# A change to a kernel

A Trainium2 kernel in Tile. Each change is traced through the code before it is run; then its result is given, and at the end why.

## The inputs

From the reference program:

~~~python
kernel_name = 'mk_adj_preln_d2_adj_256_8bd7a6'
def setup_inputs(seed: int = 0):
    np.random.seed(seed)
    _w = jnp.asarray
    def _rec_inputs():
        import jax
        import jax.numpy as jnp
        _gk = jax.random.key(seed)
        x = -0.0002928 + 1 * jax.random.normal(jax.random.fold_in(_gk, 1), (16, 1024, 256), jnp.float32)
        _a = jax.random.bernoulli(jax.random.fold_in(_gk, 2), 0.00390625, (1024, 1024))
        _a = jnp.logical_or(_a, jnp.swapaxes(_a, -1, -2))
        _a = jnp.logical_or(_a, jnp.eye(1024, dtype=bool))
        _af = _a.astype(jnp.float32)
        _af = _af * jax.random.uniform(jax.random.fold_in(_gk, 3), (1024, 1024), jnp.float32, 0.05, 5.06092)
        adj = _af
        return x, adj
    x, adj = _rec_inputs()
    def _L0_gnn_setup():
        import jax, jax.numpy as jnp
        import numpy as np
        HEADS = 4
        key = jax.random.key(seed)
        k1, k2, k3 = jax.random.split(key, 3)
        B, N, C = (16, 1024, 256)
        x = jax.random.normal(k1, (B, N, C), dtype=jnp.float32)
        para = jnp.ones((1, C, 32, 32), dtype=jnp.float32)
        adj = jax.random.normal(k2, (N, N), dtype=jnp.float32)
        kv_w = jax.random.normal(k3, (C, 2 * C), dtype=jnp.float32) * 0.02
        return {'x': x, 'para': para, 'adj': adj, 'kv_w': kv_w}
    _L0_gnn_all = _L0_gnn_setup()
    _L0_gnn_in = {k: v for k, v in _L0_gnn_all.items() if k in ('para', 'kv_w', )}
    del _L0_gnn_all
    def _L1_gnn_setup():
        import jax, jax.numpy as jnp
        import numpy as np
        EPS = 1e-05
        def _batchnorm(x, gamma, beta):
            mu = jnp.mean(x, axis=0)
            var = jnp.var(x, axis=0)
            return (x - mu) * jax.lax.rsqrt(var + EPS) * gamma + beta
        key = jax.random.key(seed)
        ks = jax.random.split(key, 4)
        b, n, d, h, o = (32, 2048, 256, 512, 256)
        features = jax.random.normal(ks[0], (b, n, d), dtype=jnp.float32)
        A = jax.random.uniform(ks[1], (n, n), dtype=jnp.float32)
        lim1 = float(np.sqrt(6.0 / (d + h)))
        W1 = jax.random.uniform(ks[2], (h, d), minval=-lim1, maxval=lim1, dtype=jnp.float32)
        b1 = jnp.zeros((h,), jnp.float32)
        lim2 = float(np.sqrt(6.0 / (h + o)))
        W2 = jax.random.uniform(ks[3], (o, h), minval=-lim2, maxval=lim2, dtype=jnp.float32)
        b2 = jnp.zeros((o,), jnp.float32)
        g1 = jnp.ones((h,), jnp.float32)
        be1 = jnp.zeros((h,), jnp.float32)
        g2 = jnp.ones((o,), jnp.float32)
        be2 = jnp.zeros((o,), jnp.float32)
        return {'features': features, 'A': A, 'W1': W1, 'b1': b1, 'g1': g1, 'be1': be1, 'W2': W2, 'b2': b2, 'g2': g2, 'be2': be2}
    _L1_gnn_all = _L1_gnn_setup()
    _L1_gnn_in = {k: v for k, v in _L1_gnn_all.items() if k in ('W1', 'b1', 'g1', 'be1', 'W2', 'b2', 'g2', 'be2', )}
    del _L1_gnn_all
    return {
        "x": x,
        "adj": adj,
        "L0_gnn_para": _L0_gnn_in["para"],
        "L0_gnn_kv_w": _L0_gnn_in["kv_w"],
        "L1_gnn_W1": _L1_gnn_in["W1"],
        "L1_gnn_b1": _L1_gnn_in["b1"],
        "L1_gnn_g1": _L1_gnn_in["g1"],
        "L1_gnn_be1": _L1_gnn_in["be1"],
        "L1_gnn_W2": _L1_gnn_in["W2"],
        "L1_gnn_b2": _L1_gnn_in["b2"],
        "L1_gnn_g2": _L1_gnn_in["g2"],
        "L1_gnn_be2": _L1_gnn_in["be2"],
    }
~~~

## The kernel

This version passes the check below.

~~~python
import math
from contextlib import ExitStack
import concourse.bass as bass
import concourse.tile as tile
from concourse import mybir
from concourse._compat import with_exitstack
from concourse.masks import make_identity
F32 = mybir.dt.float32
AF = mybir.ActivationFunctionType
ALU = mybir.AluOpType
AX = mybir.AxisListType
PSUM = bass.MemoryType.PSUM
DRAM = bass.MemoryType.DRAM
P = 128
HEADS = 4
EPS = 1e-5
@with_exitstack
def gnn_two_layers_kernel(
    ctx: ExitStack,
    tc: tile.TileContext,
    x: bass.AP,
    adj: bass.AP,
    adj_t: bass.AP,
    para: bass.AP,
    kv_w: bass.AP,
    w1_t: bass.AP,
    w2_t: bass.AP,
    vecs: bass.AP,
    out: bass.AP,
):
    nc = tc.nc
    B, N, C = x.shape
    H1 = w1_t.shape[1]
    NT = N // P
    CC = C // P
    HC = H1 // P
    HD = C // HEADS
    FB = 512
    NH = N // FB
    TH = 2
    NP = NT // TH
    HW = P // 2
    NG = NT // 2
    SCALE = (1.0 + 1e-06) / (math.sqrt(HD) + 1e-06)
    const = ctx.enter_context(tc.tile_pool(name="const", bufs=1))
    dram = ctx.enter_context(tc.tile_pool(name="dram", bufs=1, space=DRAM))
    ident = const.tile([P, P], F32, name="ident")
    make_identity(nc, ident)
    neg_half = const.tile([P, NT], F32, name="neg_half")
    nc.gpsimd.memset(neg_half, -0.5)
    vec = const.tile([P, 18], F32, name="vec")
    nc.sync.dma_start(out=vec, in_=vecs)
    b1, g1, be1 = (vec[:, i * HC : (i + 1) * HC] for i in range(3))
    b2, g2, be2 = (vec[:, 3 * HC + i * CC : 3 * HC + (i + 1) * CC] for i in range(3))
    stats1 = const.tile([P, HC, B * NH, 6], F32, name="stats1")
    stats2 = const.tile([P, CC, B * NH, 6], F32, name="stats2")
    x1_d = [dram.tile([P, NT, C], F32, name=f"x1_d{b}") for b in range(B)]
    aht_d = dram.tile([NH, NP, P, TH, FB], F32, name="aht_d")
    y1_d = [dram.tile([P, HC, FB], F32, name=f"y1_d{i}") for i in range(B * NH)]
    UNITS = B * CC * NH
    seen = const.tile([P, UNITS, FB // P, 2], F32, name="seen")
    ones = const.tile([P, 1], F32, name="ones")
    nc.gpsimd.memset(ones, 1.0)
    def rsqrt(dst, src, add, tmp):
        nc.gpsimd.tensor_scalar_add(tmp, src, add)
        nc.gpsimd.tensor_tensor(dst, tmp, neg_half[:, : dst.shape[1]], op=ALU.pow)
    def layers(shifted):
        kind = "s" if shifted else "f"
        st = ExitStack()
        big = st.enter_context(tc.tile_pool(name=f"big_{kind}", bufs=1))
        p1 = st.enter_context(tc.tile_pool(name=f"p1_{kind}", bufs=1))
        p2 = st.enter_context(tc.tile_pool(name=f"p2_{kind}", bufs=2))
        p3 = st.enter_context(tc.tile_pool(name=f"p3_{kind}", bufs=3))
        p4 = st.enter_context(tc.tile_pool(name=f"p4_{kind}", bufs=4))
        p5 = st.enter_context(tc.tile_pool(name=f"p5_{kind}", bufs=5))
        ps_sc = st.enter_context(tc.tile_pool(name=f"ps_sc_{kind}", bufs=2, space=PSUM))
        ps_o = st.enter_context(tc.tile_pool(name=f"ps_o_{kind}", bufs=1, space=PSUM))
        ps_t = st.enter_context(tc.tile_pool(name=f"ps_t_{kind}", bufs=1, space=PSUM))
        ps_mm = st.enter_context(tc.tile_pool(name=f"ps_mm_{kind}", bufs=2, space=PSUM))
        xs, hs, hts, ats, qs, ks, vs = {}, {}, {}, {}, {}, {}, {}
        csums, cbcs, weighted = {}, {}, {}
        complete = set()
        def bank(name):
            return ps_mm.tile([P, FB], F32, tag="mm", name=name)
        def product(dst, left, right, start, stop):
            for e in range(2):
                r = slice(e * HW, (e + 1) * HW)
                nc.tensor.matmul(dst[r], left[:, r], right, start=start, stop=stop)
        def load_x(b):
            xs[b] = p3.tile([P, NT, C], F32, tag="x", name=f"x_{b}")
            for half in range(2):
                t = slice(half * NT // 2, (half + 1) * NT // 2)
                nc.sync.dma_start(
                    out=xs[b][:, t], in_=x[b].rearrange("(t p) c -> p t c", p=P)[:, t]
                )
        def load_adj(q, th, name):
            t = p4.tile([P, TH, FB], F32, tag="adj", name=name)
            nc.sync.dma_start(
                out=t,
                in_=adj[th * TH * P : (th + 1) * TH * P, q * FB : (q + 1) * FB].rearrange(
                    "(t p) m -> p t m", p=P
                ),
            )
            return t
        load_x(0)
        kvw = big.tile([P, CC, 2 * C], F32, name="kvw")
        nc.sync.dma_start(out=kvw, in_=kv_w.rearrange("(k p) j -> p k j", p=P))
        para_sb = big.tile([P, CC, N], F32, name="para_sb")
        nc.sync.dma_start(out=para_sb, in_=para.rearrange("(k p) n -> p k n", p=P))
        w1 = big.tile([P, CC, H1], F32, name="w1")
        rows = big.tile([P, NH, NT], F32, name="rows")
        def broadcast_row(dst, col, name):
            for g in range(NT // 4):
                cb = p2.tile([P, 4, P], F32, tag="cb", name=f"cb_{name}_{g}")
                nc.vector.tensor_copy(
                    cb, col[:, 4 * g : 4 * g + 4].unsqueeze(2).to_broadcast([P, 4, P])
                )
                pt = bank(f"cbp_{name}_{g}")
                for j in range(4):
                    nc.tensor.transpose(pt[:, j * P : (j + 1) * P], cb[:, j, :], ident)
                nc.scalar.copy(dst[:, g * FB : (g + 1) * FB], pt)
                yield 0.5
        def load_adj_t(t, name):
            tile_ = p4.tile([P, N], F32, tag="adj", name=f"{name}_{t}")
            nc.sync.dma_start(out=tile_, in_=adj_t[t * P : (t + 1) * P, :])
            return tile_
        deg_sm = big.tile([P, 6, NT], F32, name="deg")
        row, diag, col, deg, tmp_deg, dinv = (deg_sm[:, i, :] for i in range(6))
        def degrees():
            nc.sync.dma_start(out=w1, in_=w1_t.rearrange("(k p) j -> p k j", p=P))
            nc.vector.tensor_reduce(row, rows.rearrange("p q t -> p t q"), AX.X, ALU.add)
            for t in range(NT):
                a = load_adj_t(t, "at1")
                db = p2.tile([P, P], F32, tag="cb", name=f"db_{t}")
                nc.vector.tensor_mul(db, a[:, t * P : (t + 1) * P], ident)
                nc.vector.tensor_reduce(diag[:, t : t + 1], db, AX.X, ALU.add)
                nc.vector.tensor_reduce(col[:, t : t + 1], a, AX.X, ALU.add)
                yield 0.0
            nc.vector.tensor_add(deg, col, row)
            nc.vector.tensor_sub(deg, deg, diag)
            rsqrt(dinv, deg, 1.0, tmp_deg)
            yield 0.0
        def graph():
            dbc = p1.tile([P, N], F32, tag="cbc", name="dbc")
            yield from broadcast_row(dbc, dinv, "deg")
            for t in range(NT):
                a = load_adj_t(t, "at2")
                blk = a[:, t * P : (t + 1) * P]
                nc.vector.tensor_add(blk, blk, ident)
                nc.vector.scalar_tensor_tensor(
                    a, a, dinv[:, t : t + 1], dbc, op0=ALU.mult, op1=ALU.mult
                )
                for g in range(NH):
                    nc.gpsimd.dma_start(
                        out=aht_d[g, t // TH, :, t % TH, :], in_=a[:, g * FB : (g + 1) * FB]
                    )
                yield 0.0
        def norm_relu(b, first):
            tag = "a" if first else "b"
            src = xs[b]
            st6 = p2.tile([P, NT, 6], F32, tag="st6", name=f"st6_{tag}_{b}")
            mv = p2.tile([P, NT, 2], F32, tag="mv", name=f"mv_{tag}_{b}")
            sm = p2.tile([P, 3, NT], F32, tag="lnsm", name=f"lnsm_{tag}_{b}")
            if first:
                csums[b] = p2.tile([P, NT], F32, tag="csum", name=f"csum_{b}")
            h = p2.tile([P, NT, C], F32, tag="h", name=f"h_{tag}_{b}")
            hs[tag, b] = h
            for half in range(2):
                ts = range(half * NT // 2, (half + 1) * NT // 2)
                sl = slice(ts[0], ts[-1] + 1)
                rstd, shift, tmp = (sm[:, i, sl] for i in range(3))
                for t in ts:
                    nc.vector.bn_stats(st6[:, t, :], src[:, t, :])
                    nc.vector.bn_aggr(mv[:, t, :], st6[:, t, :])
                rsqrt(rstd, mv[:, sl, 1], EPS, tmp)
                nc.vector.scalar_tensor_tensor(
                    shift, mv[:, sl, 0], -1.0, rstd, op0=ALU.mult, op1=ALU.mult
                )
                for t in ts:
                    nc.scalar.activation(
                        h[:, t, :],
                        src[:, t, :],
                        AF.Relu,
                        bias=sm[:, 1, t : t + 1],
                        scale=sm[:, 0, t : t + 1],
                        accum_out=csums[b][:, t : t + 1] if first else None,
                    )
                yield 0.0
        def transposed(b):
            h = hs["a", b]
            hts[b] = []
            for k in range(CC):
                ht = p3.tile([P, N], F32, tag="ht", name=f"ht_{b}_{k}")
                hts[b].append(ht)
                for g in range(NH):
                    pt = bank(f"htp_{b}_{k}_{g}")
                    for j in range(FB // P):
                        t = g * (FB // P) + j
                        nc.tensor.transpose(
                            pt[:, j * P : (j + 1) * P], h[:, t, k * P : (k + 1) * P], ident
                        )
                    copy = nc.scalar.copy if g else nc.vector.tensor_copy
                    copy(ht[:, g * FB : (g + 1) * FB], pt)
                    yield 0.5
        def weights(b, upto):
            csum, cbc = csums[b], cbcs[b]
            made = weighted.setdefault(b, [])
            while len(made) <= min(upto, NH * NP - 1):
                q, th = divmod(len(made), NP)
                a = load_adj(q, th, f"adj_{b}_{q}_{th}")
                w = p3.tile([P, TH, FB], F32, tag="w", name=f"w_{b}_{q}_{th}")
                if b == 0:
                    nc.vector.tensor_reduce(
                        rows[:, q, th * TH : (th + 1) * TH], a, AX.X, ALU.add
                    )
                for t in range(TH):
                    nc.scalar.activation(
                        w[:, t, :],
                        cbc[:, q * FB : (q + 1) * FB],
                        AF.Abs,
                        bias=csum[:, th * TH + t : th * TH + t + 1],
                        scale=-1.0,
                    )
                nc.scalar.activation(w, w, AF.Tanh, scale=-0.5 / C)
                nc.vector.scalar_tensor_tensor(w, w, 1.0, a, op0=ALU.add, op1=ALU.mult)
                made.append(w)
        def differences(b):
            cbcs[b] = p1.tile([P, N], F32, tag="cbc", name=f"cbc_{b}")
            yield from broadcast_row(cbcs[b], csums[b], f"c{b}")
            weights(b, 2)
        def queries(b):
            h = hs["a", b]
            qs[b] = [p4.tile([P, N], F32, tag="q", name=f"q_{b}_{k}") for k in range(CC)]
            for q in range(NH):
                cols = slice(q * FB, (q + 1) * FB)
                pgs = [bank(f"pg_{b}_{q}_{k}") for k in range(CC)]
                for th in range(NP):
                    i = q * NP + th
                    weights(b, i + 2)
                    for k in range(CC):
                        for j in range(TH):
                            t = th * TH + j
                            product(
                                pgs[k],
                                h[:, t, k * P : (k + 1) * P],
                                weighted[b][i][:, j, :],
                                t == 0,
                                t == NT - 1,
                            )
                        if th == NP - 1:
                            dst = qs[b][k][:, cols]
                            nc.vector.tensor_mul(dst, pgs[k], para_sb[:, k, cols])
                            nc.scalar.activation(dst, dst, AF.Relu, scale=SCALE)
                        yield 1.71
        def keys_values(b):
            ht = hts[b]
            ks[b] = [p4.tile([P, N], F32, tag="k", name=f"k_{b}_{k}") for k in range(CC)]
            for j in range(CC):
                for g in range(NH):
                    cols = slice(g * FB, (g + 1) * FB)
                    pk = bank(f"pk_{b}_{j}_{g}")
                    for k in range(CC):
                        product(
                            pk, kvw[:, k, j * P : (j + 1) * P], ht[k][:, cols], k == 0, k == CC - 1
                        )
                    nc.scalar.copy(ks[b][j][:, cols], pk)
                    yield 1.71
            vs[b] = [p4.tile([P, NT, P], F32, tag="v", name=f"v_{b}_{k}") for k in range(CC)]
            for g in range(NT // 2):
                pv = bank(f"pv_{b}_{g}").rearrange("p (j c) -> p j c", j=2)
                for j in range(2):
                    t = 2 * g + j
                    for k in range(CC):
                        product(
                            pv[:, j, :],
                            ht[k][:, t * P : (t + 1) * P],
                            kvw[:, k, C : 2 * C],
                            k == 0,
                            k == CC - 1,
                        )
                for k in range(CC):
                    nc.vector.tensor_copy(
                        vs[b][k][:, 2 * g : 2 * g + 2, :], pv[:, :, k * P : (k + 1) * P]
                    )
                yield 1.71
        def aggregate(b):
            h = hs["b", b]
            pieces = []
            def load(upto):
                while len(pieces) <= min(upto, NH * NP - 1):
                    g, th = divmod(len(pieces), NP)
                    a = p4.tile([P, TH, FB], F32, tag="adj", name=f"aht_{b}_{g}_{th}")
                    nc.sync.dma_start(out=a, in_=aht_d[g, th])
                    pieces.append(a)
            ats[b] = []
            for g in range(NH):
                at = p3.tile([P, CC, FB], F32, tag="ht", name=f"at_{b}_{g}")
                ats[b].append(at)
                pas = [bank(f"pa_{b}_{g}_{k}") for k in range(CC)]
                for th in range(NP):
                    i = g * NP + th
                    load(i + 2)
                    for k in range(CC):
                        for j in range(TH):
                            t = th * TH + j
                            product(
                                pas[k],
                                h[:, t, k * P : (k + 1) * P],
                                pieces[i][:, j, :],
                                t == 0,
                                t == NT - 1,
                            )
                        if th == NP - 1:
                            nc.vector.tensor_copy(at[:, k, :], pas[k])
                        yield 1.71
        def hidden(b):
            at = ats[b]
            parts = [(g, j) for g in range(NH) for j in range(HC)]
            if b == B - 1:
                parts.sort(key=lambda part: part[1])
            for g, j in parts:
                i = b * NH + g
                py = bank(f"py_{i}_{j}")
                for k in range(CC):
                    product(
                        py, w1[:, k, j * P : (j + 1) * P], at[g][:, k, :], k == 0, k == CC - 1
                    )
                y = p2.tile([P, FB], F32, tag="y", name=f"y_{i}_{j}")
                nc.scalar.activation(y, py, AF.Identity, bias=b1[:, j : j + 1])
                nc.vector.bn_stats(stats1[:, j, i, :], y)
                nc.gpsimd.dma_start(out=y1_d[i][:, j, :], in_=y)
                yield 1.71
        def normed(b):
            halves = norm_relu(b, False)
            for half in range(2):
                while (b, half) not in complete:
                    yield 0.1
                yield from halves if half else [next(halves)]
            nc.gpsimd.dma_start(out=x1_d[b], in_=xs[b])
        def load_and_norm(b):
            load_x(b)
            yield 0.0
            yield from norm_relu(b, True)
        def weave(main, *sides):
            side = (piece for part in sides for piece in part)
            for cost in main:
                yield cost + next(side, 0.0)
            yield from side
        def background(b):
            nothing = iter(())
            more = b + 1 < B
            if b == 0:
                yield from weave(queries(1), degrees())
                yield from weave(keys_values(1), graph())
                yield from load_and_norm(2)
            else:
                if more:
                    yield from weave(queries(b + 1), normed(b - 1))
                    yield from keys_values(b + 1)
                else:
                    yield from normed(b - 1)
                yield from weave(
                    aggregate(b - 1), load_and_norm(b + 2) if b + 2 < B else nothing
                )
            products = hidden(b - 1) if b > 0 else nothing
            for _ in range(HC):
                if b > 0:
                    yield next(products)
            if b + 2 < B:
                yield from differences(b + 2)
                yield from transposed(b + 2)
            yield from products
        def run(*parts):
            for part in parts:
                for _ in part:
                    pass
        def shifted_attention(b):
            for hd in range(HEADS):
                k, e = divmod(hd, 2)
                r = slice(e * HD, (e + 1) * HD)
                for t in range(NT):
                    name = f"{b}_{hd}_{t}"
                    sc = ps_sc.tile([P, N], F32, tag="sc", name=f"sc_{name}")
                    for g in range(NH):
                        nc.tensor.matmul(
                            sc[:, g * FB : (g + 1) * FB],
                            qs[b][k][r, t * P : (t + 1) * P],
                            ks[b][k][r, g * FB : (g + 1) * FB],
                            start=True,
                            stop=True,
                        )
                    sm = p2.tile([P, 3], F32, tag="smx", name=f"smx_{name}")
                    nc.vector.tensor_reduce(sm[:, 0:1], sc, AX.X, ALU.max, negate=True)
                    pr = p5.tile([P, N], F32, tag="p", name=f"p_{name}")
                    nc.scalar.activation(
                        pr, sc, AF.Exp, bias=sm[:, 0:1], accum_out=sm[:, 1:2]
                    )
                    nc.vector.reciprocal(sm[:, 2:3], sm[:, 1:2])
                    pt = p5.tile([P, N], F32, tag="p", name=f"pt_{name}")
                    for g in range(NH):
                        tp = bank(f"tp_{name}_{g}")
                        for j in range(FB // P):
                            m = g * (FB // P) + j
                            nc.tensor.transpose(
                                tp[:, j * P : (j + 1) * P], pr[:, m * P : (m + 1) * P], ident
                            )
                        nc.scalar.copy(pt[:, g * FB : (g + 1) * FB], tp)
                    po = bank(f"po_{name}")
                    for m in range(NT):
                        nc.tensor.matmul(
                            po[:, :HD],
                            pt[:, m * P : (m + 1) * P],
                            vs[b][k][:, m, r],
                            start=(m == 0),
                            stop=(m == NT - 1),
                        )
                    dst = xs[b][:, t, hd * HD : (hd + 1) * HD]
                    nc.vector.scalar_tensor_tensor(
                        dst, po[:, :HD], sm[:, 2:3], dst, op0=ALU.mult, op1=ALU.add
                    )
        def scores(b, k, f, g):
            made = []
            for m in (2 * g, 2 * g + 1):
                sc = ps_sc.tile([P, 2, FB], F32, tag="sc", name=f"sc_{b}_{k}_{f}_{m}")
                for e in range(2):
                    r = slice(e * HD, (e + 1) * HD)
                    nc.tensor.matmul(
                        sc[:, e, :],
                        ks[b][k][r, m * P : (m + 1) * P],
                        qs[b][k][r, f * FB : (f + 1) * FB],
                        start=True,
                        stop=True,
                    )
                pr = p5.tile([P, 2, FB], F32, tag="p", name=f"p_{b}_{k}_{f}_{m}")
                nc.scalar.activation(pr, sc, AF.Exp)
                made.append(pr)
            return made
        class Unit:
            def __init__(self, b, k, f):
                self.at = (b, k, f)
                self.name = f"{b}_{k}_{f}"
                self.acc = None
            def add(self, pr):
                if self.acc is None:
                    self.acc = p2.tile([P, 2, FB], F32, tag="acc", name=f"acc_{self.name}")
                    self.held = pr
                elif self.held is not None:
                    nc.vector.tensor_add(self.acc, self.held, pr)
                    self.held = None
                else:
                    nc.vector.tensor_add(self.acc, self.acc, pr)
            def values(self, g, prs):
                b, k, f = self.at
                if g == 0:
                    self.o = ps_o.tile([P, FB], F32, tag="o", name=f"o_{self.name}")
                for i, pr in enumerate(prs):
                    m = 2 * g + i
                    for e in range(2):
                        r = slice(e * HD, (e + 1) * HD)
                        nc.tensor.matmul(
                            self.o[r, :],
                            vs[b][k][:, m, r],
                            pr[:, e, :],
                            start=(m == 0),
                            stop=(m == NT - 1),
                        )
                if g == NG - 1:
                    self.os = p2.tile([P, FB], F32, tag="os", name=f"os_{self.name}")
                    nc.scalar.copy(self.os, self.o)
            def finish(self):
                b, k, f = self.at
                J = FB // P
                sums = ps_o.tile([P, J, 2], F32, tag="o", name=f"sums_{self.name}")
                for j in range(J):
                    for e in range(2):
                        nc.tensor.matmul(
                            sums[:, j, e : e + 1],
                            self.acc[:, e, j * P : (j + 1) * P],
                            ones,
                            start=True,
                            stop=True,
                        )
                inv = seen[:, (b * CC + k) * NH + f]
                nc.vector.reciprocal(inv, sums)
                pt = ps_t.tile([P, FB], F32, tag="ot", name=f"ot_{self.name}")
                for j in range(J):
                    nc.tensor.transpose(
                        pt[:, j * P : (j + 1) * P], self.os[:, j * P : (j + 1) * P], ident
                    )
                nc.vector.tensor_mul(
                    self.os.rearrange("p (j e c) -> p j e c", e=2, c=HD),
                    pt.rearrange("p (j e c) -> p j e c", e=2, c=HD),
                    inv.unsqueeze(3).to_broadcast([P, J, 2, HD]),
                )
                dst = xs[b][:, f * J : (f + 1) * J, k * P : (k + 1) * P]
                nc.vector.tensor_add(dst, self.os.rearrange("p (j c) -> p j c", c=P), dst)
                if k == CC - 1:
                    complete.add((b, f))
        def attention():
            units = [Unit(b, k, f) for b in range(B) for k in range(CC) for f in range(NH)]
            steps = [(u, g) for u in units for g in range(NG)]
            per_graph = CC * NH * NG
            before = ended = None
            bg, done, total = iter(()), 0.0, 0.0
            for s in range(len(steps) + 2):
                adds = []
                if s < len(steps):
                    unit, g = steps[s]
                    b = unit.at[0]
                    if s % per_graph == 0:
                        run(bg)
                        bg, done = background(b), 0.0
                        total = 41.0 * (b + 1 < B) + 41.0 * (b > 0) + 3.0 * (b + 2 < B)
                        total -= 12.0 * (b == B - 1)
                    made = scores(*unit.at, g)
                    adds = list(made)
                    due = total * (s % per_graph + 1) / per_graph
                else:
                    due += 3.0
                if ended is not None:
                    ended.finish()
                    if (B - 1, ended.at[2]) in complete:
                        yield
                ended = None
                if before is not None:
                    (last, g_last), prs = before
                    last.values(g_last, prs)
                    if g_last == NG - 1:
                        ended = last
                while done < due:
                    cost = next(bg, None)
                    if adds:
                        unit.add(adds.pop(0))
                    if cost is None:
                        break
                    done += cost
                for pr in adds:
                    unit.add(pr)
                before = (steps[s], made) if s < len(steps) else None
            run(bg)
        with st:
            if shifted:
                for b in range(B):
                    if b == 0:
                        run(norm_relu(0, True))
                    else:
                        run(load_and_norm(b))
                    run(differences(b), transposed(b), queries(b))
                    if b == 0:
                        run(degrees(), graph())
                    run(keys_values(b))
                    shifted_attention(b)
                    complete.update((b, half) for half in range(2))
                    run(normed(b), aggregate(b), hidden(b))
            else:
                with tc.manual_schedule(engines={mybir.EngineType.PE}):
                    run(norm_relu(0, True), differences(0), transposed(0), keys_values(0))
                    run(weave(queries(0), load_and_norm(1)), differences(1), transposed(1))
                    end = normed(B - 1)
                    for _ in attention():
                        next(end)
                    run(end, aggregate(B - 1), hidden(B - 1))
    def second(kind, midway=None):
        st = ExitStack()
        wp = st.enter_context(tc.tile_pool(name=f"wp_{kind}", bufs=1))
        yp = st.enter_context(tc.tile_pool(name=f"yp_{kind}", bufs=1))
        xp = st.enter_context(tc.tile_pool(name=f"xp_{kind}", bufs=5))
        io = st.enter_context(tc.tile_pool(name=f"io_{kind}", bufs=3))
        ps = st.enter_context(tc.tile_pool(name=f"ps_{kind}", bufs=4, space=PSUM))
        def affine(stats, gamma, beta, n, name):
            mv = wp.tile([P, n, 2], F32, name=f"mv_{name}")
            sm = wp.tile([P, 4, n], F32, name=f"sm_{name}")
            for j in range(n):
                nc.vector.bn_aggr(mv[:, j, :], stats[:, j].rearrange("p a s -> p (a s)"))
            s, sh, rstd, tmp = (sm[:, i, :] for i in range(4))
            rsqrt(rstd, mv[:, :, 1], EPS, tmp)
            nc.vector.tensor_mul(s, rstd, gamma)
            nc.vector.tensor_mul(sh, mv[:, :, 0], s)
            nc.vector.tensor_sub(sh, beta, sh)
            return s, sh
        xos = []
        def load_x1():
            b = len(xos)
            pool, tag = (xp, "xo") if b % 8 < 5 else (io, "yin")
            xo = pool.tile([P, NT, C], F32, tag=tag, name=f"xo_{kind}_{b}")
            nc.sync.dma_start(out=xo, in_=x1_d[b])
            xos.append(xo)
        with st:
            w2 = wp.tile([P, HC, C], F32, name="w2")
            nc.sync.dma_start(out=w2, in_=w2_t.rearrange("(k p) c -> p k c", p=P))
            s1, sh1 = affine(stats1, g1, be1, HC, "1")
            y2 = [yp.tile([P, CC, N], F32, name=f"y2_{kind}_{b}") for b in range(B)]
            for i in range(B * NH):
                b, g = divmod(i, NH)
                y = io.tile([P, HC, FB], F32, tag="yin", name=f"yin_{kind}_{i}")
                nc.sync.dma_start(out=y, in_=y1_d[i])
                for j in range(HC):
                    nc.scalar.activation(
                        y[:, j, :],
                        y[:, j, :],
                        AF.Relu,
                        bias=sh1[:, j : j + 1],
                        scale=s1[:, j : j + 1],
                    )
                for k in range(CC):
                    pz = ps.tile([P, FB], F32, tag="pz", name=f"pz_{kind}_{i}_{k}")
                    for j in range(HC):
                        nc.tensor.matmul(
                            pz,
                            w2[:, j, k * P : (k + 1) * P],
                            y[:, j, :],
                            start=(j == 0),
                            stop=(j == HC - 1),
                        )
                    dst = y2[b][:, k, g * FB : (g + 1) * FB]
                    nc.vector.tensor_scalar_add(dst, pz, b2[:, k : k + 1])
                    nc.vector.bn_stats(stats2[:, k, i, :], dst)
                if i % 4 == 3 and len(xos) < 5:
                    load_x1()
                if i == B * NH // 2 and midway is not None:
                    midway(ps.tile([P, FB], F32, tag="pz", name=f"good_{kind}")[:, 0:1])
            s2, sh2 = affine(stats2, g2, be2, CC, "2")
            for b in range(B):
                while len(xos) < min(b + 8, B):
                    load_x1()
                xo = xos[b]
                for k in range(CC):
                    nc.scalar.activation(
                        y2[b][:, k, :],
                        y2[b][:, k, :],
                        AF.Identity,
                        bias=sh2[:, k : k + 1],
                        scale=s2[:, k : k + 1],
                    )
                for g in range(NT // 2):
                    pt = ps.tile([P, 2, C], F32, tag="pz", name=f"pt_{kind}_{b}_{g}")
                    for j in range(2):
                        t = 2 * g + j
                        for k in range(CC):
                            nc.tensor.transpose(
                                pt[:, j, k * P : (k + 1) * P],
                                y2[b][:, k, t * P : (t + 1) * P],
                                ident,
                            )
                    dst = xo[:, 2 * g : 2 * g + 2, :]
                    nc.vector.tensor_add(dst, pt, dst)
                nc.gpsimd.dma_start(out=out[b].rearrange("(t p) c -> p t c", p=P), in_=xo)
    fp = ctx.enter_context(tc.tile_pool(name="fp", bufs=1))
    bad = fp.tile([1, 1], mybir.dt.int32, name="bad")
    def flag(good):
        ext = fp.tile([P, 4], F32, name="ext")
        flat = seen.rearrange("p u j e -> p (u j e)")
        nc.vector.tensor_reduce(ext[:, 0:1], flat, AX.X, ALU.max)
        nc.vector.tensor_reduce(ext[:, 1:2], flat, AX.X, ALU.min)
        nc.vector.tensor_scalar(ext[:, 0:1], ext[:, 0:1], 1e25, None, op0=ALU.is_le)
        nc.vector.tensor_scalar(ext[:, 1:2], ext[:, 1:2], 1e-30, None, op0=ALU.is_ge)
        nc.vector.tensor_mul(ext[:, 2:3], ext[:, 0:1], ext[:, 1:2])
        nc.tensor.matmul(good[0:1, :], ext[:, 2:3], ones, start=True, stop=True)
        nc.vector.tensor_scalar(bad, good[0:1, :], -1.0, float(P), op0=ALU.mult, op1=ALU.add)
    layers(False)
    second("f", flag)
    again = nc.values_load(bad[0:1, 0:1], min_val=0, max_val=P)
    with tc.If(again > 0):
        layers(True)
        second("s")
def kernel(**inputs):
    import numpy as _np
    import concourse.bacc as _bacc
    from concourse.bass_utils import run_bass_kernel_spmd as _run
    a = {k: _np.asarray(v) for k, v in inputs.items()}
    B, N, C = a["x"].shape
    def columns(v):
        return v.reshape(-1, P).T
    arrays = {
        "x": a["x"],
        "adj": a["adj"],
        "adj_t": a["adj"].T,
        "para": a["L0_gnn_para"].reshape(C, N),
        "kv_w": a["L0_gnn_kv_w"],
        "w1_t": a["L1_gnn_W1"].T,
        "w2_t": a["L1_gnn_W2"].T,
        "vecs": _np.concatenate(
            [columns(a["L1_gnn_" + n]) for n in ("b1", "g1", "be1", "b2", "g2", "be2")], axis=1
        ),
    }
    arrays = {f"in_{k}_dram": _np.ascontiguousarray(v) for k, v in arrays.items()}
    nc = _bacc.Bacc("TRN2", target_bir_lowering=False, num_devices=1)
    args = [
        nc.dram_tensor(k, v.shape, mybir.dt.from_np(v.dtype), kind="ExternalInput").ap()
        for k, v in arrays.items()
    ]
    args.append(nc.dram_tensor("out_0_dram", (B, N, C), F32, kind="ExternalOutput").ap())
    with tile.TileContext(nc) as tc:
        gnn_two_layers_kernel(tc, *args)
    r = _run(nc, [arrays], core_ids=[0])
    return r.results[0]["out_0_dram"]
~~~

## The check

Each version is built for the chip and then run in the instruction-level simulator with its race detector on. The run must end, and the outputs must be finite and agree with the reference within bounds. A version can fail by a data race, a semaphore race, a deadlock, NaN or inf, wrong values, a read of memory that it has not written, or a refusal by the build. The simulator fills memory that was never written with NaN and refuses most reads of bytes that still belong to an earlier tile. Tile gives a tile its slot at its first write; tiles of one tag take their slots in the order in which the code first writes them, while other ready work may be reordered; a deadlock over slots is found when the kernel is built.

## Change 1, to the kernel above

~~~diff
--- before.py
+++ after.py
@@ -1,5 +1,6 @@
 import math
 from contextlib import ExitStack
+from itertools import chain
 import concourse.bass as bass
 import concourse.tile as tile
 from concourse import mybir
@@ -58,8 +59,8 @@
     aht_d = dram.tile([NH, NP, P, TH, FB], F32, name="aht_d")
     y1_d = [dram.tile([P, HC, FB], F32, name=f"y1_d{i}") for i in range(B * NH)]
     UNITS = B * CC * NH
-    seen = const.tile([P, UNITS, FB // P, 2], F32, name="seen")
-    ones = const.tile([P, 1], F32, name="ones")
+    seen = const.tile([P, 2, UNITS], F32, name="seen")
+    ones = const.tile([P, HD], F32, name="ones")
     nc.gpsimd.memset(ones, 1.0)
     def rsqrt(dst, src, add, tmp):
         nc.gpsimd.tensor_scalar_add(tmp, src, add)
@@ -186,6 +187,11 @@
                         accum_out=csums[b][:, t : t + 1] if first else None,
                     )
                 yield 0.0
+        TOP = -1.0
+        def at_tops(main):
+            for _ in range(2, 8, 2):
+                yield TOP
+                yield sum(cost for _, cost in zip(range(2), main))
         def transposed(b):
             h = hs["a", b]
             hts[b] = []
@@ -208,7 +214,7 @@
             while len(made) <= min(upto, NH * NP - 1):
                 q, th = divmod(len(made), NP)
                 a = load_adj(q, th, f"adj_{b}_{q}_{th}")
-                w = p3.tile([P, TH, FB], F32, tag="w", name=f"w_{b}_{q}_{th}")
+                w = p4.tile([P, TH, FB], F32, tag="w", name=f"w_{b}_{q}_{th}")
                 if b == 0:
                     nc.vector.tensor_reduce(
                         rows[:, q, th * TH : (th + 1) * TH], a, AX.X, ALU.add
@@ -227,7 +233,6 @@
         def differences(b):
             cbcs[b] = p1.tile([P, N], F32, tag="cbc", name=f"cbc_{b}")
             yield from broadcast_row(cbcs[b], csums[b], f"c{b}")
-            weights(b, 2)
         def queries(b):
             h = hs["a", b]
             qs[b] = [p4.tile([P, N], F32, tag="q", name=f"q_{b}_{k}") for k in range(CC)]
@@ -236,7 +241,7 @@
                 pgs = [bank(f"pg_{b}_{q}_{k}") for k in range(CC)]
                 for th in range(NP):
                     i = q * NP + th
-                    weights(b, i + 2)
+                    weights(b, i + 3)
                     for k in range(CC):
                         for j in range(TH):
                             t = th * TH + j
@@ -317,7 +322,7 @@
             at = ats[b]
             parts = [(g, j) for g in range(NH) for j in range(HC)]
             if b == B - 1:
-                parts.sort(key=lambda part: part[1])
+                parts.sort(key=lambda part: part[1] + 1.5 * part[0])
             for g, j in parts:
                 i = b * NH + g
                 py = bank(f"py_{i}_{j}")
@@ -325,7 +330,7 @@
                     product(
                         py, w1[:, k, j * P : (j + 1) * P], at[g][:, k, :], k == 0, k == CC - 1
                     )
-                y = p2.tile([P, FB], F32, tag="y", name=f"y_{i}_{j}")
+                y = p4.tile([P, FB], F32, tag="y", name=f"y_{i}_{j}")
                 nc.scalar.activation(y, py, AF.Identity, bias=b1[:, j : j + 1])
                 nc.vector.bn_stats(stats1[:, j, i, :], y)
                 nc.gpsimd.dma_start(out=y1_d[i][:, j, :], in_=y)
@@ -363,12 +368,12 @@
                     aggregate(b - 1), load_and_norm(b + 2) if b + 2 < B else nothing
                 )
             products = hidden(b - 1) if b > 0 else nothing
-            for _ in range(HC):
+            for _ in range(2):
                 if b > 0:
                     yield next(products)
             if b + 2 < B:
-                yield from differences(b + 2)
-                yield from transposed(b + 2)
+                yield from at_tops(chain(differences(b + 2), transposed(b + 2)))
+                weights(b + 2, 2)
             yield from products
         def run(*parts):
             for part in parts:
@@ -467,33 +472,32 @@
                 if g == NG - 1:
                     self.os = p2.tile([P, FB], F32, tag="os", name=f"os_{self.name}")
                     nc.scalar.copy(self.os, self.o)
+            def divide(self):
+                b, k, f = self.at
+                self.pt = ps_t.tile([P, FB], F32, tag="t", name=f"sums_{self.name}")
+                for e in range(2):
+                    r = slice(e * HD, (e + 1) * HD)
+                    nc.tensor.matmul(
+                        self.pt[r, :], ones, self.acc[:, e, :], start=True, stop=True
+                    )
+                inv = p1.tile([P, FB], F32, tag="inv", name=f"inv_{self.name}")
+                for j in range(FB // P):
+                    c = slice(j * P, (j + 1) * P)
+                    nc.vector.reciprocal(inv[:, c], self.pt[:, c])
+                nc.vector.tensor_mul(self.os, self.os, inv)
+                u = (b * CC + k) * NH + f
+                nc.vector.tensor_reduce(seen[:, 0, u : u + 1], inv, AX.X, ALU.max)
+                nc.vector.tensor_reduce(seen[:, 1, u : u + 1], inv, AX.X, ALU.min)
             def finish(self):
                 b, k, f = self.at
                 J = FB // P
-                sums = ps_o.tile([P, J, 2], F32, tag="o", name=f"sums_{self.name}")
-                for j in range(J):
-                    for e in range(2):
-                        nc.tensor.matmul(
-                            sums[:, j, e : e + 1],
-                            self.acc[:, e, j * P : (j + 1) * P],
-                            ones,
-                            start=True,
-                            stop=True,
-                        )
-                inv = seen[:, (b * CC + k) * NH + f]
-                nc.vector.reciprocal(inv, sums)
-                pt = ps_t.tile([P, FB], F32, tag="ot", name=f"ot_{self.name}")
+                pt = ps_t.tile([P, FB], F32, tag="t", name=f"ot_{self.name}")
                 for j in range(J):
                     nc.tensor.transpose(
                         pt[:, j * P : (j + 1) * P], self.os[:, j * P : (j + 1) * P], ident
                     )
-                nc.vector.tensor_mul(
-                    self.os.rearrange("p (j e c) -> p j e c", e=2, c=HD),
-                    pt.rearrange("p (j e c) -> p j e c", e=2, c=HD),
-                    inv.unsqueeze(3).to_broadcast([P, J, 2, HD]),
-                )
                 dst = xs[b][:, f * J : (f + 1) * J, k * P : (k + 1) * P]
-                nc.vector.tensor_add(dst, self.os.rearrange("p (j c) -> p j c", c=P), dst)
+                nc.vector.tensor_add(dst, pt.rearrange("p (j c) -> p j c", c=P), dst)
                 if k == CC - 1:
                     complete.add((b, f))
         def attention():
@@ -501,7 +505,7 @@
             steps = [(u, g) for u in units for g in range(NG)]
             per_graph = CC * NH * NG
             before = ended = None
-            bg, done, total = iter(()), 0.0, 0.0
+            bg, done, total, top = iter(()), 0.0, 0.0, False
             for s in range(len(steps) + 2):
                 adds = []
                 if s < len(steps):
@@ -509,6 +513,7 @@
                     b = unit.at[0]
                     if s % per_graph == 0:
                         run(bg)
+                        top = False
                         bg, done = background(b), 0.0
                         total = 41.0 * (b + 1 < B) + 41.0 * (b > 0) + 3.0 * (b + 2 < B)
                         total -= 12.0 * (b == B - 1)
@@ -522,18 +527,25 @@
                     if (B - 1, ended.at[2]) in complete:
                         yield
                 ended = None
+                if top:
+                    done += next(bg)
+                    top = False
                 if before is not None:
                     (last, g_last), prs = before
                     last.values(g_last, prs)
                     if g_last == NG - 1:
+                        last.divide()
                         ended = last
-                while done < due:
+                while done < due and not top:
                     cost = next(bg, None)
                     if adds:
                         unit.add(adds.pop(0))
                     if cost is None:
                         break
-                    done += cost
+                    if cost == TOP:
+                        top = True
+                    else:
+                        done += cost
                 for pr in adds:
                     unit.add(pr)
                 before = (steps[s], made) if s < len(steps) else None
@@ -545,7 +557,8 @@
                         run(norm_relu(0, True))
                     else:
                         run(load_and_norm(b))
-                    run(differences(b), transposed(b), queries(b))
+                    run(differences(b), transposed(b))
+                    run(queries(b))
                     if b == 0:
                         run(degrees(), graph())
                     run(keys_values(b))
@@ -554,8 +567,11 @@
                     run(normed(b), aggregate(b), hidden(b))
             else:
                 with tc.manual_schedule(engines={mybir.EngineType.PE}):
-                    run(norm_relu(0, True), differences(0), transposed(0), keys_values(0))
+                    run(norm_relu(0, True), differences(0), transposed(0))
+                    weights(0, 2)
+                    run(keys_values(0))
                     run(weave(queries(0), load_and_norm(1)), differences(1), transposed(1))
+                    weights(1, 2)
                     end = normed(B - 1)
                     for _ in attention():
                         next(end)
@@ -649,13 +665,12 @@
     bad = fp.tile([1, 1], mybir.dt.int32, name="bad")
     def flag(good):
         ext = fp.tile([P, 4], F32, name="ext")
-        flat = seen.rearrange("p u j e -> p (u j e)")
-        nc.vector.tensor_reduce(ext[:, 0:1], flat, AX.X, ALU.max)
-        nc.vector.tensor_reduce(ext[:, 1:2], flat, AX.X, ALU.min)
+        nc.vector.tensor_reduce(ext[:, 0:1], seen[:, 0, :], AX.X, ALU.max)
+        nc.vector.tensor_reduce(ext[:, 1:2], seen[:, 1, :], AX.X, ALU.min)
         nc.vector.tensor_scalar(ext[:, 0:1], ext[:, 0:1], 1e25, None, op0=ALU.is_le)
         nc.vector.tensor_scalar(ext[:, 1:2], ext[:, 1:2], 1e-30, None, op0=ALU.is_ge)
         nc.vector.tensor_mul(ext[:, 2:3], ext[:, 0:1], ext[:, 1:2])
-        nc.tensor.matmul(good[0:1, :], ext[:, 2:3], ones, start=True, stop=True)
+        nc.tensor.matmul(good[0:1, :], ext[:, 2:3], ones[:, 0:1], start=True, stop=True)
         nc.vector.tensor_scalar(bad, good[0:1, :], -1.0, float(P), op0=ALU.mult, op1=ALU.add)
     layers(False)
     second("f", flag)
~~~

### Trace

1. Hunks, in order.
- `chain` is imported.
- `seen` goes from [P, 64, 4, 2] to [P, 2, 64], and `ones` from [P, 1] to [P, 64].
- `at_tops` and `TOP` are new; they meter a generator in pairs.
- Tag `w` moves from 3 to 4 slots.
- `differences` loses `weights(b, 2)`, and `queries` looks ahead by 3.
- `hidden` sorts the last graph by another key; tag `y` moves from 2 to 4 slots.
- `background` issues 2 products (was `HC`) before the new graph's differences and transposes, then calls `weights(b + 2, 2)`.
- `Unit.divide` is new, with PSUM tag `t` and SBUF tag `inv`; `finish` only transposes and adds.
- `attention` gains the `top` flag and a call of `last.divide()`.
- The set-up calls are regrouped, and `flag` reads the new `seen`.

2. Shapes: B=16, N=1024, C=256, H1=512, so NT=8, CC=2, HC=4, HD=64, NH=2, NP=4, NG=4, UNITS=64. `HD` is assigned above `ones`, so the name exists.

3. SBUF space, bytes per partition:
- const: ident 512, neg_half 32, vec 96 padded, stats1 3072, stats2 1536, seen 512, ones 256, together 6016.
- big: 4096+8192+4096+64+192 = 16640.
- p1: 4096+2048 = 6144.
- p2: (2048+192+64+96+32+8192+4096+2048)·2 = 33536.
- p3: (8192+4096)·3 = 36864.
- p4: (adj, q, k, v, w at 4096 each, y 2048)·4 = 90112.
- p5: 20480.
- The sum is 209792, plus 64 for `fp`, against about 208 KiB = 212992 usable. It fits by about 3 KB.
- PSUM: sc 2·2 banks, o 1, t 1, mm 2, which is exactly 8.

4. Does `at_tops` lose a piece? `range(2, 8, 2)` gives three trips. `zip(range(2), main)` asks the range first, so the third request ends before `main` is touched. Two pieces per trip make six; `broadcast_row` yields 2 and `transposed` 2·2 = 4. Each yield follows its copy, so no instruction is left behind the sixth.

5. Can the marker be miscounted? Other costs are 0 or positive, so `cost == TOP` is true only for -1.0. After a marker, the next step does `done += next(bg)`, which is the sum that follows it. At a graph boundary `run(bg)` drains whatever remains and `top = False` clears the flag. Nothing is skipped.

6. Do the `w` slots hold with look-ahead 3? In trip i, w(i+3) is first written while w(i), w(i+1) and w(i+2) are unread; that is four tiles in four slots. w(i-1) had its matmuls in the trip before. At i=0, made 0..3; at i=4, w7 takes w3's slot; afterwards the `NH * NP - 1` cap stops it. The `adj` tiles feeding them are consumed at once by the `scalar_tensor_tensor`. For b=2 the early `weights(b + 2, 2)` follows all of `queries(b+1)`, so its tiles follow w7 of the previous graph.

7. `divide`: the stationary `ones` [128, 64] and moving `acc[:, e, :]` [128, 512] give a [64, 512] output at partition 0 or 64 of one 2 KiB bank. Each half is a single start-and-stop matmul in its own quadrants, so clearing one half's written bits leaves the other alone, as the Trainium skill's PSUM page scopes a zero region. Every row of half e holds head e's sum per query, matching `os` rows `r`. The eighth `add` is emitted in the step of g=3's scores, one step before `divide`, so `acc` is complete. VectorE takes one PSUM input (`self.pt[:, c]`), and `inv` and `os` are in SBUF. `seen` column u is filled for all 64 units before `flag` reads it. The `ot` tile waits for the reciprocals, which need nothing later.

8. Now the moved product count. Who shares slots with `transposed(b+2)`? `ht = p3.tile([P, N], F32, tag="ht", ...)` and `at = p3.tile([P, CC, FB], F32, tag="ht", ...)` use one tag with three slots. Take b=1. Order of first writes: ht_2_0 and ht_2_1 (read last by `keys_values(2)`), at_0_0, at_0_1, then ht_3_0, ht_3_1. After `aggregate(0)`, at_0_0 and at_0_1 hold two slots. ht_3_0 takes the third and is not read until `keys_values(3)`, in the next graph. ht_3_1 needs at_0_0 or at_0_1 to be released.

9. When is at_0_0 last read? `parts` for b-1=0 is (0,0),(0,1),(0,2),(0,3),(1,0)…; all four g=0 products read at_0_0. The former `range(HC)` issued exactly those four before the transposes, which freed it. `for _ in range(2)` now issues (0,0) and (0,1) only; (0,2) and (0,3) come in `yield from products`, after `at_tops`. at_0_1 is read by the g=1 products, later still.

10. Could the two late products overtake? The fast path runs in `tc.manual_schedule(engines={mybir.EngineType.PE})`, so TensorE keeps the written order, and the `mm` banks add their own chain. Bank order: htp_3_0_0, htp_3_0_1, htp_3_1_0, htp_3_1_1, py_0_2, py_0_3 over two slots. py_0_2 needs the bank of htp_3_1_0 or of htp_3_1_1. Either bank is released by its copy `copy(ht[:, g * FB : (g + 1) * FB], pt)`, a write of ht_3_1. That write waits for at_0_0, whose remaining readers are py_0_2 and py_0_3. The circle is closed, whatever ScalarE and VectorE reorder, since the `ht` and `mm` tags keep their first-write order.

11. Does b=0 meet it earlier? There `products` is `nothing` and no `at` tile exists; ht_1_0 and ht_1_1 are released by `keys_values(1)`, so ht_2_0 and ht_2_1 fit. The circle begins with graph 1.

12. Remaining places. The last graph's sort key only permutes the eight products after both `at` tiles are made. The shifted path runs `hidden(b)` fully before the next `transposed`, so it has no such circle. `ones[:, 0:1]` keeps `flag`'s matmul at one column.

13. Weighing: space, arithmetic and the new reciprocal path close. The slot circle of steps 8 to 10 is certain on every schedule, and it is met while slots are assigned, before any simulation. The forecast is a deadlock over tag `ht`, held by `mm`, found by the build at b=1.

Verdict before the run: it deadlocks (chance of passing: 3 in 100).

### Result

The version deadlocked.

~~~text
DeadlockException: Deadlock detected!
Tile x_4_2503 (needed by I-2504, InstDMACopy from kernel.py::94) is waiting for a slot of tag 'x' of pool 'p3_f' (bufs=3); all of that tag's slots are held by x_1_359, x_2_1180, x_3_1683.
Tile py_0_2_2048 (needed by I-2049, InstMatmult from kernel.py::89) is waiting for a slot of tag 'mm' of pool 'ps_mm_f' (bufs=2); all of that tag's slots are held by htp_3_1_0_2015, htp_3_1_1_2021.
Tile ht_3_1_2014 (needed by I-2026, InstTensorCopy from kernel.py::209) is waiting for a slot of tag 'ht' of pool 'p3_f' (bufs=3); all of that tag's slots are held by at_0_0_1670, at_0_1_1824, ht_3_0_1995.
Tile w_3_1_0_2171 (needed by I-2172, InstActivation from kernel.py::223) is waiting for a slot of tag 'w' of pool 'p4_f' (bufs=4); all of that tag's slots are held by w_3_0_0_2029, w_3_0_1_2036, w_3_0_2_2043, w_3_0_3_2135.
Tile aht_1_0_0_2493 (needed by I-2494, InstDMACopy from kernel.py::298) is waiting for a slot of tag 'adj' of pool 'p4_f' (bufs=4); all of that tag's slots are held by adj_3_1_0_2169, adj_3_1_1_2221, adj_3_1_2_2238, adj_3_1_3_2274.
If the tiles on a line above must be live at the same time, raise bufs= for their tag or give some of them another tag.
  line 708, in kernel: with tile.TileContext(nc) as tc:
~~~

## Trying a fix

Steps 8 to 10 found this: py_0_2 waits for the banks of htp_3_1_0 and htp_3_1_1, while ht_3_1 waits behind at_0_0, at_0_1 and ht_3_0. `for _ in range(2):` set it off; putting all four readers of at_0_0 before that transpose breaks the circle.

~~~diff
--- before.py
+++ after.py
@@ -369,5 +369,5 @@
                 )
             products = hidden(b - 1) if b > 0 else nothing
-            for _ in range(2):
+            for _ in range(HC):
                 if b > 0:
                     yield next(products)
~~~

`HC` is 4, so py_0_0 to py_0_3 stand before the transposes in TensorE's order. Their end frees at_0_0 for ht_3_1, and the g=1 products need only at_0_1, already held. The same holds in every later graph. No slot or byte is added. Two more products before the markers may leave more of `at_tops` to `run(bg)` at the graph boundary, which clears `top`. A second fault hidden in `divide` or the look-ahead remains the main risk, a small one. Chance of passing: 88 in 100.

The patched version passed the check.

The pass confirms that this slot circle was the fault; the patched version was not run on a chip. The patch cures it, giving up the change's postponing of `py_0_2` and `py_0_3`. It is enough that both products precede the transposes for `ht_3_1`: they could also stand after those for `ht_3_0`. "in every later graph" is false: graphs 14 and 15 make no transposes there.

## Why change 1 failed

Tiles of one tag are first written in code order, as the section on the check states, and a slot frees only after its tile's last access, here a read, which agrees with the held slots that the message lists. The starting kernel shares the tag between both kinds of tile too. There `for _ in range(HC)` issued all the g=0 products before the transposes, and that order alone protected the three slots.

On a chip. The build stops while the instructions are being ordered, so no program exists and nothing reaches a chip.

The trace in hindsight. Steps 8 to 10 decided it, and they hold.

The recount agrees: step 3's 209792 bytes, step 4's six pieces, step 6's four live `w` tiles and step 9's four readers. Step 3's padding of small tiles rests on a reading of the allocator, yet the patched version keeps the same tiles and fits.

The failing result by itself leaves the race and value questions of steps 5 and 7 not run. The patched version keeps `divide`, `seen`, `at_tops` and the `top` flag, and its pass settles them for the simulator. No second fault showed.

To carry over. When a change moves the readers of a tile behind the first write of later tiles of the same tag, list that tag's slots and last readers in written order. Then check whether the delayed readers wait for anything that comes only after the waiting write, through a slot of any tag or an engine's kept order; here it was a PSUM bank that the waiting write would have drained.
